# A change to a kernel

A Trainium2 kernel in raw Bass. Each change is traced through the code before it is run; then its result is given, and at the end why.

## The inputs

The reference program's inputs, by name, type and shape:

~~~text
L0_attn_x: float32 [1, 2048, 256]
L0_attn_w_qkv: float32 [768, 256]
L0_attn_w_out: float32 [256, 256]
L0_ffn_rg_w: float32 [16, 256]
L0_ffn_ru_w: float32 [16, 256]
L0_ffn_extra_scale: float32 [16]
L0_ffn_extra_bias: float32 [16]
L0_ffn_Wg: float32 [16, 176, 256]
L0_ffn_Wu: float32 [16, 176, 256]
L0_ffn_Wd: float32 [16, 256, 176]
L0_ffn_Sg: float32 [352, 256]
L0_ffn_Su: float32 [352, 256]
L0_ffn_Sd: float32 [256, 352]
L0_c: float32 [1, 256]
L0_wmod: float32 [256, 1536]
~~~

## The kernel

This version passes the check below. Parts that the changes do not touch are left out, as marked.

~~~python
from contextlib import ExitStack
import concourse.bass as bass
from concourse import mybir
P = 128
S_LEN, D = 2048, 256
HEADS, DH = 16, 16
CH = 64
KD = D // P
TILES = S_LEN // P
GROUPS = TILES // 2
NE, TOPK, FI = 16, 4, 176
FH = FI // 2
# ... lines 13 to 16 left out
BIG = 2.0 ** 100
HALF = 2 * DH
VALID = 3 * HALF
MASKS = 2 * (CH - 1)
WIN = 3 * CH
CAP = S_LEN + P
STEPS = (S_LEN * TOPK + NE * (P - 1)) // P
ONE_V = 2 * DH
VC = ONE_V + 1
WIDE = 3
UNROLL, STEPS_RUN = 24, STEPS
# ... lines 28 to 34 stand in the diff
IDS = D + NE
HI_IN_TAIL, HI_AHEAD, LO_AHEAD = 11, 13, 5
LOW_STEPS = (0, 1, 3, 4, 5, 7, 8, 9, 11, 12, 13)
PLACES = TOPK * S_LEN
LD = 3 * 16
# ... lines 40 to 47 left out
    eng.nop(nofuse=True)
# ... lines 49 to 55 left out
def runs(n, low, high=None):
    return not isinstance(n, int) or (n >= low and (high is None or n <= high))
class Chain:
    def __init__(self, eng, sem, base):
        self.eng, self.sem, self.base, self.k = eng, sem, base, 0
    def mark(self, ins):
        ins.then_inc(self.sem, 1)
        self.k += 1
        return self
    def wait(self, is_plain=False):
        self.eng.wait_ge(self.sem, self.base + self.k)
# ... lines 67 to 73 left out
def inverse_std(eng, ch, mv, nw, rs, nm):
    v, y, a, b = [nw[:, i, :] for i in range(4)]
    ch.mark(eng.tensor_scalar(v, mv[:, :, 1], EPS, None, ALU.add)).wait()
    ch.mark(eng.tensor_scalar(y.bitcast(I32), v.bitcast(I32), -0.5, float(0x5F3759DF), ALU.mult, ALU.add)).wait()
    for i in range(3):
        ch.mark(eng.scalar_tensor_tensor(out=a, in0=y, scalar=-0.5, in1=y, op0=ALU.mult, op1=ALU.mult)).wait()
        ch.mark(eng.tensor_tensor(b, a, v, ALU.mult)).wait()
        to = rs[:, :] if i == 2 else y
        ch.mark(eng.scalar_tensor_tensor(out=to, in0=b, scalar=1.5, in1=y, op0=ALU.add, op1=ALU.mult)).wait()
    ch.mark(eng.scalar_tensor_tensor(out=nm[:, :], in0=mv[:, :, 0], scalar=-1.0, in1=rs[:, :], op0=ALU.mult, op1=ALU.mult))
def load_queries(eng, T, g, loaded):
    for r in range(3):
        rows = T["q_scr"][g, r % 2].rearrange("m c (d h) x -> (c d) m (h x)", d=DH)
        eng.dma_start(T["QC"][r * HALF:(r + 1) * HALF].rearrange("p (m h) j x -> p m (h j x)", m=2).bitcast(F32), rows).then_inc(loaded, 16)
def load_keys(eng, T, g, par, m, loaded):
    hs = slice(m * HEADS // 2, (m + 1) * HEADS // 2)
    for r in range(3):
        rows = T["k_scr"][g, r // 2, m].rearrange("c (d h) x -> (c d) (h x)", d=DH)
        eng.dma_start(T["K2"][par][r * HALF:(r + 1) * HALF, hs, :].rearrange("p h x -> p (h x)").bitcast(F32), rows).then_inc(loaded, 16)
# ... lines 93 to 96 left out
def store_rows(eng, T, g, u):
    eng.wait_ge(T["qk_lo"], 4 * g + 4)
    eng.dma_start(T["q_scr"][g].rearrange("l m c p x -> p (l m c) x"),
                  T["q_ev"][u].rearrange("p l m (c x) -> p (l m c) x", c=2).bitcast(F32)).then_inc(T["qk_st"][u], 16)
    eng.dma_start(T["k_scr"][g].rearrange("l m c p x -> p (l m c) x"),
                  T["k_ev"][u].rearrange("p l m (c x) -> p (l m c) x", c=2).bitcast(F32)).then_inc(T["qk_st"][u], 16)
def values(eng, T, bank, g, j, halves):
    u, hT, w_hl = g % 2, T["hT"], T["w_hl"]
    win = slice(CH * j, CH * (j + 2))
# ... lines 106 to 110 left out
def keep_values(eng, T, bank, g, j):
    eng.wait_ge(T["v_mm"], 2 * g + j + 1)
    plain(eng)
    eng.activation(T["VW"][:, bass.ds(HEADS * (2 * g + j), HEADS), 0:2 * DH].rearrange("p h (w d) -> p w h d", w=2),
                   bank.rearrange("p (w h d) -> p w h d", w=2, h=HEADS), ACT.Copy).then_inc(T["v_ev"], 1)
def split_hi(eng, T, e):
    eng.activation(T["gu_hi"][:, e, :], T["raw"][:, e, 0:W_GU], ACT.Copy).then_inc(T["w_hi2"], 1)
    eng.activation(T["dn_hi"][0:FH, e, :], T["raw"][0:FH, e, W_GU:W_EXP], ACT.Copy).then_inc(T["w_hi2"], 1)
def fill_up(nc, eng, A, T, low, high):
    for e in range(low, high):
        row = eng.value_load(T["pad_i"][0:1, e:e + 1])
        row = nc.s_assert_within(row, 0, NE * CAP, skip_runtime_bounds_check_because="a count of at most 2048 rows")
        eng.dma_start(T["xs_scr"][bass.ds(row, P), :], A["pads"][e * P:(e + 1) * P, :]).then_inc(T["pad_st"], 16)
def load_raw(eng, A, T, low, high, loaded):
    at = slice(low, high)
    eng.dma_start(T["raw"][:, at, 0:W_GU], A["egu"][:, at].rearrange("p e k x -> p e (k x)")).then_inc(loaded, 16)
    eng.dma_start(T["raw"][0:FH, at, W_GU:W_EXP], A["ed"][:, at].rearrange("p e k x -> p e (k x)")).then_inc(loaded, 16)
def project_qkv(nc, A, T, ctx, own):
# ... lines 129 to 132 left out
    def sem(name):
        return own.enter_context(nc.semaphore(name))
    def sems(name, n):
        return [sem(f"{name}{i}") for i in range(n)]
    ident, iota_e, mod, VW, K2, MM = [T[x] for x in ("ident", "iota_e", "mod", "VW", "K2", "MM")]
    mask_key, mask_qry, tri, r_hl, esc, wo_hl = [T[x] for x in ("mask_key", "mask_qry", "tri", "r_hl", "esc", "wo_hl")]
    q_scr, k_scr = T["q_scr"], T["k_scr"]
    lent_used = [0]
    def lent(*shape):
        at, size = lent_used[0], shape[0] * shape[1] * (shape[2] if len(shape) > 2 else 1)
        lent_used[0] = at + size
        flat = T["lent"][:, at:at + size]
# ... lines 145 to 156 left out
    mk_raw = sb("mk_raw", [MASKS + 1, 2, P])
# ... lines 158 to 160 left out
    x_in = [x_low[:, 0], x_low[:, 1], x_high[:, 0], x_high[:, 1]]
# ... lines 162 to 164 left out
    ln_rs = sb("ln_rs", [P, 3, 5])
    ln_nm = sb("ln_nm", [P, 3, 5])
    xn_f = sb("xn_f", [P, 3, D])
    m_raw = T["m_raw"]
    xn = lent(2, D)
    h_t = lent(2, D)
    h = sb("h", [P, 2, D])
    q_ev, k_ev = [], []
    for at in (0, FIRST * W_EXP - 4 * (2 * P + 2 * WIN)):
        for ev, width in ((q_ev, 2 * P), (k_ev, 2 * WIN)):
            ev.append(T["lent"][:, at:at + 4 * width].bitcast(F32R).rearrange("p (l m x) -> p l m x", l=2, m=2))
            at += 4 * width
    TH = [pb(f"TH{i}", [P, 512]) for i in range(2)]
    QB = [pb(f"QB{i}", [P, 512]) for i in range(4)]
    VB = [pb(f"VB{i}", [P, 512]) for i in range(2)]
    c_ld, wm_ld, w_ld, k_ld, e_ld = sem("c_ld"), sems("wm_ld", 2), sem("w_ld"), sem("k_ld"), sem("e_ld")
    id_ld, wo_ld, vb_cp, r_hi, no_row = sem("id_ld"), sem("wo_ld"), sem("vb_cp"), sem("r_hi"), sem("no_row")
    c_exp, c_dve, c_col_done = sem("c_exp"), sem("c_dve"), sem("c_col_done")
    mod_mm, mod_cp, gate_dve = sem("mod_mm"), sem("mod_cp"), sem("gate_dve")
    w_hi, w_lo, wo_dve, wo_hi, wo_lo, cst = [sem(x) for x in ("w_hi", "w_lo", "wo_dve", "wo_hi", "wo_lo", "cst")]
# ... lines 185 to 191 stand in the diff
    v_mm, v_ev = sem("v_mm"), sem("v_ev")
    T.update(valid_set=valid_set, k_ld=k_ld, e_ld=e_ld, z_st=z_st, cst=cst, mod_cp=mod_cp, wo_lo=wo_lo, qk_lo=qk_lo, qk_st=qk_st,
             q0_ld=q0_ld, k0_ld=k0_ld, k1_ld=k1_ld, v_mm=v_mm, v_ev=v_ev, q_ev=q_ev, k_ev=k_ev, h1_ready=h1_ready)
    block = T["block"]
    x_t = A["x"].rearrange("(c n q) d -> n c q d", c=2, n=TILES)
    def for_groups(eng, body):
        for g in range(GROUPS):
            body(g, g % 2, g // 2)
    @block.sync
    def _(eng):
        eng.dma_start(c_in[:, :], A["c"]).then_inc(c_ld, 16)
        def load_in(g):
            for c in range(2):
                first = c * (S_LEN // 2) + g * P
                eng.dma_start(x_in[g % 4][c * CH:(c + 1) * CH], A["x"][first:first + P, :].rearrange("(j q) d -> q j d", j=2)
# ... lines 207 to 214 stand in the diff
        eng.dma_start(tri_raw[:, :, :], A["tris"]).then_inc(k_ld, 16)
        eng.dma_start(w_raw[:, :, 3 * D:4 * D], A["wo"]).then_inc(wo_ld, 16)
        eng.dma_start(iota_e[:, :, :], A["iotas"]).then_inc(k_ld, 16)
        eng.dma_start(T["half"][:, :], A["halves"]).then_inc(k_ld, 16)
        eng.dma_start(T["ids"][:, :], A["ids"]).then_inc(z_st, 16)
        eng.dma_start(T["steps_c"][:, :], A["steps"]).then_inc(z_st, 16)
        eng.wait_ge(ln1_act, 2)
        load_in(3)
        eng.dma_start(r_raw[:, :, 0:NE], A["rg"]).then_inc(e_ld, 16)
        eng.dma_start(r_raw[:, :, NE:2 * NE], A["ru"]).then_inc(e_ld, 16)
        eng.dma_start(esc[:, 0, :], A["escale"].partition_broadcast(P)).then_inc(e_ld, 16)
        eng.dma_start(esc[:, 1, :], A["ebias"].partition_broadcast(P)).then_inc(e_ld, 16)
        eng.wait_ge(ln1_act, 4)
        load_in(4)
# ... lines 229 to 239 stand in the diff
            if g == GROUPS - 4:
                for m in range(2):
                    load_keys(eng, T, 0, 0, m, k0_ld)
            if g == GROUPS - 3:
                eng.wait_ge(qk_st[1], 32)
                for m in range(2):
                    load_keys(eng, T, 1, 1, m, k1_ld)
        for_groups(eng, group)
    @block.scalar
    def _(eng):
# ... lines 250 to 266 stand in the diff
        def w_high(j):
            eng.wait_ge(w_ld, 48)
            eng.activation(w_hl[:, :, 0, j * D:(j + 1) * D], w_raw[:, :, j * D:(j + 1) * D], ACT.Copy).then_inc(w_hi, 1)
        def h_hi(g, par, tiles):
            eng.wait_ge(th1_mm, g + 2)
# ... lines 272 to 274 left out
            v = TH[par][:, :].rearrange("p (j k c q) -> p j k c q", j=2, k=KD, c=2)
            for j in tiles:
                eng.activation(hT[:, par, :, 0, :, CH * (1 + j):CH * (2 + j)], v[:, j], ACT.Copy).then_inc(hT_hi, 1)
        eng.wait_ge(ln1_dve, L1_FRONT)
# ... lines 279 to 295 stand in the diff
                    eng.wait_ge(qk_st[u], 32 * i)
                eng.wait_ge(qk_mm, 4 * g + j + 1)
# ... lines 298 to 303 stand in the diff
                eng.wait_ge(k_ld, 64)
                eng.wait_ge(valid_set, 4)
                eng.wait_ge(q0_ld, LD)
            if GROUPS - 3 <= g < GROUPS - 1:
                c = g - (GROUPS - 3)
                eng.activation(T["Q2"][0][:, :, c, :], T["QC"][:, :, 0, :], ACT.Copy,
                               scale=T["half"][0:VALID + 1, c:c + 1]).then_inc(T["q_spread"], 1)
            if g < GROUPS - 1:
                for j in range(2):
                    keep_values(eng, T, VB[j][:, :], g, j)
            if 1 <= g <= 2:
                eng.wait_ge(k_ld, 64)
                eng.activation(MM[g - 1][0:MASKS, :].rearrange("p (h x) -> p h x", h=HEADS),
                               mk_raw[0:MASKS, 1:2, :].broadcast_to([MASKS, HEADS, P]), ACT.Copy).then_inc(cst, 1)
            if g == 3:
                eng.activation(mask_key[:, :], mk_raw[:, 0, :], ACT.Copy).then_inc(cst, 1)
                eng.activation(mask_qry[:, :], mk_raw[0:MASKS, 1, :], ACT.Copy).then_inc(cst, 1)
                eng.activation(tri[:, :, :], tri_raw[:, :, :], ACT.Copy).then_inc(cst, 1)
            if g == 4:
                eng.wait_ge(e_ld, 64)
                eng.activation(r_hl[:, :, 0, :], r_raw[:, :, :], ACT.Copy).then_inc(r_hi, 1)
            if isinstance(g, int) and g == GROUPS - 3:
                eng.wait_ge(wo_dve, KD)
                eng.activation(wo_hl[:, :, 0, :], w_raw[:, :, 3 * D:4 * D], ACT.Copy).then_inc(wo_hi, 1)
# ... lines 328 to 350 stand in the diff
            if runs(g, 2):
                eng.wait_ge(v_mm, 2 * g - 2)
            plain(eng)
            a = hT[:, par].rearrange("p k l c x -> p (k l c) x")
# ... lines 355 to 374 stand in the diff
        def f(ap):
            return ap.bitcast(F32)
        eng.memset(ones_f[:, :], 1.0).then_inc(c_dve, 1)
        ch = Chain(eng, c_dve, 1)
        eng.wait_ge(c_exp, 1)
        ch.mark(eng.tensor_scalar(c_tmp[:, 1, :], c_tmp[:, 0, :], 1.0, None, ALU.add)).wait()
        ch.mark(eng.reciprocal(c_tmp[:, 2, :], c_tmp[:, 1, :])).wait()
        ch.mark(eng.tensor_tensor(c_tmp[:, 3, :], c_in[:, :], c_tmp[:, 2, :], ALU.mult)).wait()
        for k in range(KD):
            eng.tensor_scalar(c_col[:, k, :], ones_f[:, :], c_tmp[:, 3, k:k + 1], None, ALU.mult).then_inc(c_col_done, 1)
        def stats(tiles, at, base):
            n = len(tiles)
            ch = Chain(eng, ln1_dve, base)
            if base:
                ch.wait()
            plain(eng)
            for j, x in enumerate(tiles):
                ch.mark(eng.bn_stats(ln_st[:, j, :], x))
            ch.wait(True)
            for j in range(n):
# ... lines 395 to 407 stand in the diff
                              f(w_hl[:, :, 0, j * D:(j + 1) * D]), ALU.subtract).then_inc(w_lo, 1)
        def h_lo(g, par, tiles):
            v = TH[par][:, :].rearrange("p (j k c q) -> p j k c q", j=2, k=KD, c=2)
            eng.wait_ge(hT_hi, 2 * g + 3 if g else 2)
            for j in tiles:
# ... lines 413 to 429 stand in the diff
        eng.tensor_tensor(hT[:, 0, :, 1, :, 0:CH], TH[1][:, D:2 * D].rearrange("p (k c q) -> p k c q", k=KD, c=2),
                          f(hT[:, 0, :, 0, :, 0:CH]), ALU.subtract).then_inc(hT_lo, 1)
        w_low(1)
        w_low(2)
        def gate(i):
            raw = m_raw[:, 3 * i, :]
            ch = Chain(eng, gate_dve, 5 * i)
            if i:
                ch.wait()
            eng.wait_ge(vb_cp, 2)
            ch.mark(eng.tensor_scalar(g_tmp[:, 2, :], raw, -1.0, 0.25, ALU.mult, ALU.max))
            ch.mark(eng.tensor_scalar(g_tmp[:, 1, :], raw, 0.0, 2.0, ALU.is_ge, ALU.mult)).wait()
            ch.mark(eng.tensor_tensor(g_tmp[:, 0, :], raw, g_tmp[:, 2, :], ALU.max)).wait()
# ... lines 443 to 460 stand in the diff
                eng.wait_ge(r_hi, 1)
                eng.tensor_tensor(r_hl[:, :, 1, :], r_raw[:, :, :], f(r_hl[:, :, 0, :]), ALU.subtract).then_inc(cst, 1)
        def group(g, u, i):
            for j, ev in enumerate((q_ev[u], q_ev[u], k_ev[u], k_ev[u])):
                eng.wait_ge(qk_hi, 4 * g + j + 1)
                eng.tensor_tensor(ev[:, 1, j % 2, :], QB[j][:, 0:ev.shape[3]], f(ev[:, 0, j % 2, :]), ALU.subtract).then_inc(qk_lo, 1)
            if runs(g, 0, GROUPS - 2):
# ... lines 468 to 471 left out
            if isinstance(g, int) and g == GROUPS - 2:
# ... lines 473 to 476 left out
    def _(eng):
        def modulation(b, bank):
            for k in range(KD):
                mm = eng.matmul(bank[:, :], c_col[:, k, :], wmod[:, k, 2 * D * b:2 * D * (b + 1)], start=(k == 0),
                                stop=(k == KD - 1))
            mm.then_inc(mod_mm, 1)
        def transpose_h(g, par, tiles):
            eng.wait_ge(h1_ready, g + 2)
            if runs(g, 1):
                eng.wait_ge(hT_lo, 2 * g + 1 if g == 1 else 2 * g - 1)
            for j in tiles:
                for k in range(KD):
                    o = (2 * j + k) * P
                    mm = eng.transpose(TH[par][:, o:o + P], h[:, j, k * P:(k + 1) * P], ident[:, :])
            mm.then_inc(th1_mm, 1)
# ... lines 492 to 502 stand in the diff
        transpose_h(0, 0, (0, 1))
        eng.wait_ge(mod_cp, 2)
        def group(g, u, i):
            eng.wait_ge(hT_lo, 2 * g + 3)
            if g:
                eng.wait_ge(carry, g)
            for j in range(4):
# ... lines 510 to 514 left out
                if j < 2:
                    dst = QB[j][:, 0:2 * P].rearrange("p (c x) -> p c x", c=2)
                    src = [[hT[:, u, k, hl, :, CH:WIN] for hl in range(2)] for k in range(KD)]
                else:
                    dst = QB[j][:, 0:2 * WIN]
                    src = [[hT[:, u, k, hl, :, :] for hl in range(2)] for k in range(KD)]
# ... lines 521 to 526 stand in the diff
                elif j == 0:
                    eng.wait_ge(vb_cp, 2)
                    eng.wait_ge(w_lo, 3)
                values(eng, T, VB[j], g, j, (0, 1)).then_inc(v_mm, 1)
        for_groups(eng, group)
def attention_and_routing(nc, A, T, ctx, own):
# ... lines 533 to 536 left out
    def sem(name):
        return own.enter_context(nc.semaphore(name))
    def sems(name, n):
        return [sem(f"{name}{i}") for i in range(n)]
    ident, iota_e, mod, VW, QC, K2, MM = [T[x] for x in ("ident", "iota_e", "mod", "VW", "QC", "K2", "MM")]
    mask_key, mask_qry, tri, r_hl, esc, wo_hl = [T[x] for x in ("mask_key", "mask_qry", "tri", "r_hl", "esc", "wo_hl")]
# ... lines 543 to 578 left out
    X, Y = pb("X", [P, 512]), pb("Y", [P, 512])
# ... lines 580 to 582 left out
    first, xres_ld = sem("first"), sems("xres_ld", 4)
    q_ld, keys_ld, q_spread, kv_zero = sem("q_ld"), sems("keys_ld", 2), T["q_spread"], sem("kv_zero")
    s_mm, s_red, mt_mm, mt_cp = sem("s_mm"), sem("s_red"), sem("mt_mm"), sem("mt_cp")
    mm_ld = sems("mm_ld", 2)
    st_mm, exp_done, pv_mm, nrm = sem("st_mm"), sem("exp_done"), sem("pv_mm"), sem("nrm")
    to_mm, oT_hi, oT_lo, out_mm, res_done = sem("to_mm"), sem("oT_hi"), sem("oT_lo"), sem("out_mm"), sem("res_done")
    ln2_dve, ln2_act, ln2_mod, h2_ready = [sem(x) for x in ("ln2_dve", "ln2_act", "ln2_mod", "h2_ready")]
    th2_mm, h2T_hi, h2T_lo = sem("th2_mm"), sem("h2T_hi"), sem("h2T_lo")
    x1_st, h2_st = sems("x1_st", 4), sems("h2_st", 2)
    r_mm, r_act, r_dve, r_pool, rank_mm, p_dve = [sem(x) for x in ("r_mm", "r_act", "r_dve", "r_pool", "rank_mm", "p_dve")]
    cnt_mm, cnt_cp, tb, col_mm, step_tab = [sem(x) for x in ("cnt_mm", "cnt_cp", "tb", "col_mm", "step_tab")]
# ... lines 594 to 600 left out
    def modulate(eng, p, sent):
        eng.wait_ge(ln2_act, 2 * p + 2)
        if runs(p, 1):
            eng.wait_ge(h2_ready, p)
        eng.tensor_tensor(h2t[:, :, :], xn2[:, :, :], mod[:, 3:4, :].broadcast_to([P, 2, D]), ALU.mult).then_inc(ln2_mod, 1)
        eng.wait_ge(ln2_mod, p + 1)
        if sent is not None:
            eng.wait_ge(h2_st[p % 2], 32 * sent + 32)
            for j in range(2):
                eng.wait_ge(disp[2 * (p % 2) + j], 16 * TOPK * sent + 16)
        eng.tensor_tensor(h2[:, slots(p), 0:D], h2t[:, :, :], mod[:, 2:3, :].broadcast_to([P, 2, D]), ALU.add).then_inc(h2_ready, 1)
    def weights(eng, g, n):
# ... lines 613 to 617 left out
        c.mark(eng.tensor_tensor(rw[:, 0], rt[:, 7, :, :], esc[:, 0:1, :].broadcast_to([P, 2, NE]), ALU.mult)).wait(True)
        c.mark(eng.tensor_scalar(rw[:, 1], rw[:, 0], 1.0, None, ALU.add)).wait()
        c.mark(eng.tensor_tensor(h2[:, slots(g), D:IDS], mask_e[:, par].bitcast(F32), rw[:, 1], ALU.mult))
        c.mark(eng.tensor_tensor(pl[:, 0], k_of[1], k_of[3], ALU.add))
        c.mark(eng.tensor_tensor(pl[:, 1], k_of[2], k_of[3], ALU.add)).wait(True)
        c.mark(eng.tensor_tensor(pl[:, 2], pl[:, 0], T["ids"][:, bass.ds(n, 2)].unsqueeze(2).broadcast_to([P, 2, NE]), ALU.add)).wait()
# ... lines 624 to 626 left out
        assert c.k == RP_OPS
    @block.sync
    def _(eng):
# ... lines 630 to 633 left out
        def load_res(n, t):
# ... lines 635 to 637 left out
            for c in range(2):
                eng.dma_start(x_res[c * CH:(c + 1) * CH, t, :], x_t[n, c]).then_inc(xres_ld[t], 16)
        def put_max(n, p2):
# ... lines 641 to 644 left out
            eng.dma_start(MM[p2][MASKS:MASKS + 1, :].bitcast(F32).rearrange("o (h x) -> o h x", h=HEADS),
                          mT[:, p2, :].bitcast(F32)).then_inc(mm_ld[p2], 16)
        def keep_x1(n, t):
            eng.wait_ge(res_done, n + 1)
            plain(eng)
            for c in range(2):
                r = c * (S_LEN // 2) + n * CH
                eng.dma_start(T["x1_scr"][r:r + CH, :], x1[c * CH:(c + 1) * CH, t, :]).then_inc(x1_st[t], 16)
        def keep_h2(p, u):
            eng.wait_ge(h2_ready, p + 1)
            plain(eng)
            for c in range(2):
                r = c * (S_LEN // 2) + p * P
                eng.dma_start(T["h2_scr"][r:r + P, :].rearrange("(a q) d -> q a d", a=2),
                              h2[c * CH:(c + 1) * CH, slots(p), 0:D]).then_inc(h2_st[u], 16)
        def queries_in(g):
            eng.wait_ge(q_spread, 4 * g)
            if not isinstance(g, int):
# ... lines 663 to 669 left out
        def tile(n, t, e, i):
# ... lines 671 to 677 left out
            if n == 0:
                store_rows(eng, T, GROUPS - 1, 1)
            if t % 2 == 1 and runs(n, 0, TILES - 4):
                queries_in(e + 2)
            if runs(n, 1):
                keep_x1(n - 1, (t - 1) % 4)
            if t % 2 == 1 and runs(n, 3):
                keep_h2(e - 1, (t // 2 + 1) % 2)
            if n == 0:
                eng.wait_ge(T["qk_st"][0], 32 * (GROUPS // 2))
            if n == 2:
                eng.wait_ge(T["qk_st"][1], 32 * (GROUPS // 2))
                eng.wait_ge(st_mm, 8)
            if isinstance(n, int) and n < 4:
                for x in range(FIRST // 4 * n, FIRST // 4 * (n + 1)):
                    eng.dma_start(T["raw"][:, x, 0:W_GU], A["egu"][:, x].rearrange("p k x -> p (k x)")).then_inc(T["w_first"], 16)
                    eng.dma_start(T["raw"][0:FH, x, W_GU:W_EXP], A["ed"][:, x].rearrange("p k x -> p (k x)")).then_inc(T["w_first"], 16)
        each_tile(tile)
        keep_x1(LAST, 3)
        keep_h2(PAIRS - 1, 1)
        eng.wait_ge(tb, TB_PAD)
        fill_up(nc, eng, A, T, 0, 11)
# ... lines 700 to 705 left out
    def _(eng):
        def max_out(n, e, p2):
# ... lines 708 to 710 left out
            eng.activation(mT[:, p2, :], Y[0:HEADS, 0:P], ACT.Copy).then_inc(mt_cp, 1)
        def o_hi(m):
            eng.wait_ge(to_mm, m + 1)
            eng.activation(oT[:, 0, :, :], Y[:, 0:D].rearrange("p (k x) -> p k x", k=KD), ACT.Copy).then_inc(oT_hi, 1)
        def normalise_x1(p, u):
            eng.wait_ge(ln2_dve, L2_OPS * (p + 1))
# ... lines 717 to 721 left out
        def h2_hi(p):
            eng.wait_ge(th2_mm, p + 1)
            eng.activation(h2T[:, 0], X[:, :].rearrange("p (a k x) -> p a k x", a=2, k=KD), ACT.Copy).then_inc(h2T_hi, 1)
        def router_exp(g, part):
            if part == 0:
                eng.wait_ge(r_mm, g + 1)
                v = X[:, 0:4 * NE].rearrange("p (a u x) -> p a u x", a=2, u=2)
# ... lines 729 to 732 left out
        def spread(n, t, c, count):
# ... lines 734 to 737 left out
            eng.activation(q2_of(n, t)[:, :, c, :], QC[:, :, t % 2, :], ACT.Copy, scale=half[0:VALID + 1, c:c + 1]).then_inc(q_spread, 1)
# ... lines 739 to 743 left out
        eng.wait_ge(T["h1_ready"], GROUPS + 1)
        for c in range(2):
            spread(1, 1, c, None)
        keep_values(eng, T, O[:, 0, :], GROUPS - 1, 0)
        max_out(0, 0, 0)
        eng.wait_ge(mt_cp, 1)
        eng.dma_start(MM[0][MASKS:MASKS + 1, :].bitcast(F32).rearrange("o (h x) -> o h x", h=HEADS),
                      mT[:, 0, :].bitcast(F32)).then_inc(mm_ld[0], 16)
        keep_values(eng, T, O[:, 1, :], GROUPS - 1, 1)
# ... lines 753 to 782 left out
        load_raw(eng, A, T, FIRST, FIRST + 4, T["w_rest"])
        load_raw(eng, A, T, FIRST + 4, NE - 1, T["w_rest"])
# ... lines 785 to 787 left out
        eng.wait_ge(T["w_first"], 32 * FIRST)
# ... lines 789 to 795 left out
        for e in range(4, FIRST):
# ... lines 797 to 800 left out
        for e in range(FIRST, HI_IN_TAIL):
            split_hi(eng, T, e)
    @block.gpsimd
    def _(eng):
        eng.nop(nofuse=True).then_inc(r_pool, RP_OPS)
        eng.wait_ge(T["mod_cp"], 4)
# ... lines 807 to 821 left out
        def tile(n, t, e, i):
            if isinstance(n, int) and n == 2:
                eng.wait_ge(st_mm, 8)
                eng.memset(K2[0][VALID:VALID + 1, :, 0:CH].bitcast(F32), 0.0).then_inc(kv_zero, 1)
                eng.wait_ge(kv_zero, 1)
            if t % 2 == 1:
                if runs(n, 3):
                    modulate(eng, e - 1, n // 4 - (t == 1) if n >= 7 else None)
# ... lines 830 to 843 left out
    def _(eng):
        def f(ap):
            return ap.bitcast(F32)
        def row_max(n, p2, q):
# ... lines 848 to 850 left out
            eng.tensor_reduce(neg_m[:, p2, 4 * q:4 * q + 4], SB[q % 2][:, :].rearrange("p (h x) -> p h x", h=4),
                              AX.X, ALU.max, negate=True).then_inc(s_red, 1)
        def normalise(m):
# ... lines 854 to 859 left out
            for c in range(2):
                r = slice(c * CH, (c + 1) * CH)
                eng.tensor_tensor(o_n[r, :].rearrange("p (b h d) -> p b h d", b=2, h=8), v[r, :, :, c * DH:(c + 1) * DH],
                                  rden[r, :, :].unsqueeze(3).broadcast_to([CH, 2, 8, DH]), ALU.mult).then_inc(nrm, 1)
# ... lines 864 to 874 left out
        def moments(m, tm, p):
            a = tm % 2
            ch = Chain(eng, ln2_dve, L2_OPS * p + 2 * a)
            if runs(p, 1) or a:
                ch.wait()
            eng.wait_ge(res_done, m + 1)
            plain(eng)
            ch.mark(eng.bn_stats(ln_st[:, a, :], x1[:, tm, :])).wait(True)
            ch.mark(eng.bn_aggr(ln_mv[:, a, :], ln_st[:, a, :]))
        def deviations(p):
            ch = Chain(eng, ln2_dve, L2_OPS * p + 4)
            if runs(p, 1):
                eng.wait_ge(ln2_act, 2 * p)
            ch.wait()
# ... lines 889 to 896 left out
        def route_scores(g):
# ... lines 898 to 902 left out
            c.mark(eng.tensor_tensor(rt[:, 3, :, :], v[:, :, 0, :], rt[:, 2, :, :], ALU.mult)).wait()
            c.mark(eng.tensor_tensor(rt[:, 4, :, :], v[:, :, 1, :], rt[:, 3, :, :], ALU.mult)).wait()
            c.mark(eng.scalar_tensor_tensor(out=rt[:, 9, :, :], in0=rt[:, 4, :, :], scalar=-1.0, in1=rt[:, 4, :, :],
                                            op0=ALU.mult, op1=ALU.max)).wait()
            c.mark(eng.tensor_reduce(r_sm[:, 0, :], rt[:, 9, :, :], AX.X, ALU.max, negate=True)).wait()
            c.mark(eng.tensor_tensor(rt[:, 5, :, :], rt[:, 9, :, :], b3(r_sm[:, 0, :]), ALU.add))
            assert c.k == 7
        def route_probs(g):
            c = Chain(eng, r_dve, R_OPS * g + 7)
            eng.wait_ge(r_act, 2 * g + 2)
            c.mark(eng.tensor_reduce(r_sm[:, 1, :], rt[:, 6, :, :], AX.X, ALU.add)).wait()
            c.mark(eng.reciprocal(r_sm[:, 2, :], r_sm[:, 1, :])).wait()
            eng.wait_ge(r_pool, RP_OPS * g + 1)
            c.mark(eng.tensor_tensor(rt[:, 7, :, :], rt[:, 6, :, :], b3(r_sm[:, 2, :]), ALU.mult)).wait()
            c.mark(eng.tensor_tensor(rt[:, 8, :, :], rt[:, 7, :, :], esc[:, 1:2, :].broadcast_to([P, 2, NE]), ALU.add))
            assert c.k == 4
        def route_choice(g, par):
# ... lines 920 to 927 left out
            c.mark(eng.tensor_scalar(pk[:, par, :, 0:TOPK], top8i[:, :, 0:TOPK], 1.0, None, ALU.mult)).wait()
            c.mark(eng.tensor_tensor(onehot[:, par], pk[:, par, :, 0:TOPK].unsqueeze(3).broadcast_to([P, 2, TOPK, NE]),
                                     iota_e[:, 0:1, :].unsqueeze(1).broadcast_to([P, 2, TOPK, NE]), ALU.is_equal)).wait()
            eng.wait_ge(rank_mm, g + 1)
            with nc.allow_low_precision(reason="zeros and ones"):
                c.mark(eng.tensor_reduce(mask_e[:, par], onehot[:, par].rearrange("p a k x -> p a x k"), AX.X, ALU.add)).wait()
# ... lines 934 to 936 left out
        def take_ranks(g, bank):
# ... lines 938 to 941 left out
            eng.tensor_tensor(rank_f[:, :, :], v, iota_e[:, 1:2, :].broadcast_to([P, 2, NE]), ALU.add).then_inc(p_dve, 1)
        def place(g):
# ... lines 944 to 946 left out
            c.mark(eng.tensor_tensor(ohs[:, :, :, :], onehot[:, par], rank_f[:, :, :].unsqueeze(2).broadcast_to([P, 2, TOPK, NE]),
                                     ALU.mult)).wait()
            c.mark(eng.tensor_reduce(pk[:, par, :, TOPK:2 * TOPK], ohs[:, :, :, :], AX.X, ALU.add)).wait()
# ... lines 950 to 954 left out
        def steps_table():
# ... lines 956 to 967 left out
            c.mark(eng.tensor_reduce(tab[:, 5, :], tab2[:, 0], AX.X, ALU.add)).wait()
            c.mark(eng.tensor_scalar(n_t, tab[:, 5, :], 1.0, None, ALU.max))
            c.mark(eng.tensor_tensor(tab2[:, 1], over(e_row, False), over(e_row, True), ALU.is_le)).wait()
            c.mark(eng.tensor_tensor(tab2[:, 0], tab2[:, 1], over(n_t, False), ALU.mult)).wait()
            c.mark(eng.tensor_reduce(cum, tab2[:, 0], AX.X, ALU.add)).wait()
# ... lines 973 to 975 left out
            c.mark(eng.tensor_reduce(col[:, 0:1], tab[:, 5, :], AX.X, ALU.add)).wait()
            c.mark(eng.tensor_scalar(tab[:, 7, :], e_row, col[:, 0:1], None, ALU.is_equal)).wait()
            c.mark(eng.tensor_tensor(tab[:, 6, :], tab[:, 7, :], shift, ALU.mult)).wait()
            c.mark(eng.tensor_reduce(col[:, 4:5], tab[:, 6, :], AX.X, ALU.add)).wait()
            c.mark(eng.scalar_tensor_tensor(out=col[:, 5:6], in0=part, scalar=float(P), in1=col[:, 4:5], op0=ALU.mult, op1=ALU.add))
            c.mark(eng.tensor_scalar(col[:, 6:7], col[:, 0:1], float(NE), float(NE * CAP), ALU.is_ge, ALU.mult)).wait()
# ... lines 982 to 991 left out
        def tile(n, t, e, i):
# ... lines 993 to 1019 left out
            if not even and n >= 5:
                take_ranks(e - 2, X)
# ... lines 1022 to 1031 left out
        modulate(eng, PAIRS - 1, None)
# ... lines 1033 to 1047 left out
    def _(eng):
        def keys(par, head, j):
            return K2[par][:, head, CH * j:CH * (j + 2)]
        def queries(n, t, head):
            return q2_of(n, t)[:, head].rearrange("p c x -> p (c x)")
        def scores(n, t, q):
# ... lines 1054 to 1057 left out
            eng.matmul(bank[:, :].rearrange("p (h x) -> p h x", h=4), mask_qry[:, :],
                       mask_key[0:MASKS, :].unsqueeze(1).broadcast_to([MASKS, 4, P]), start=True, stop=True)
# ... lines 1060 to 1063 left out
        def scores_t(n, t, q):
# ... lines 1065 to 1068 left out
            eng.matmul(bank[:, :], mask_key[:, :], MM[p2][:, 4 * P * q:4 * P * (q + 1)], start=True, stop=True)
# ... lines 1070 to 1073 left out
        def weigh(n, q):
            eng.wait_ge(exp_done, 4 * n + q + 1)
            for hh in range(4):
                head = 4 * q + hh
                at = (head % 8) * VC
                mm = eng.matmul(O[:, head // 8, at:at + WIDE * VC], prob[:, q, hh * P:(hh + 1) * P],
                                VW[:, bass.ds(HEADS * n + head, WIDE), :].rearrange("p h x -> p (h x)"), start=True, stop=True)
            mm.then_inc(pv_mm, 1)
        def transpose_max(n, p2):
            eng.wait_ge(s_red, 4 * n + 4)
            eng.transpose(Y[0:HEADS, 0:P], neg_m[:, p2, :], ident[:, :]).then_inc(mt_mm, 1)
        def transpose_o(m):
            eng.wait_ge(nrm, 3 * m + 3)
            for k in range(KD):
                mm = eng.transpose(Y[:, k * P:(k + 1) * P], o_n[:, k * P:(k + 1) * P], ident[:, :])
# ... lines 1089 to 1093 left out
        def transpose_h2(p):
            eng.wait_ge(h2_ready, p + 1)
            for a in range(2):
                for k in range(KD):
                    o = (2 * a + k) * P
                    mm = eng.transpose(X[:, o:o + P], h2[:, slots(p).start + a, k * P:(k + 1) * P], ident[:, :])
            mm.then_inc(th2_mm, 1)
        def router(g):
            eng.wait_ge(h2T_lo, g + 1)
            for a in range(2):
                mm = three(eng, X[:, a * 2 * NE:(a + 1) * 2 * NE],
# ... lines 1105 to 1112 left out
        eng.nop(nofuse=True).then_inc(rank_mm, 1)
# ... lines 1114 to 1116 left out
        eng.wait_ge(T["qk_lo"], 4 * GROUPS - 2)
        scores(0, 0, 0)
        scores(0, 0, 1)
        eng.wait_ge(T["v_ev"], 2 * GROUPS - 3)
        values(eng, T, O[:, 0, :], GROUPS - 1, 0, (0, 1)).then_inc(T["v_mm"], 1)
        scores(0, 0, 2)
        scores(0, 0, 3)
        eng.wait_ge(T["v_ev"], 2 * GROUPS - 2)
        values(eng, T, O[:, 1, :], GROUPS - 1, 1, (0,))
        transpose_max(0, 0)
        values(eng, T, O[:, 1, :], GROUPS - 1, 1, (1,)).then_inc(T["v_mm"], 1)
# ... lines 1128 to 1133 stand in the diff
            par, p2, m = (t // 2) % 2, t % 2, n - 1
            even, n1, t1 = t % 2 == 0, n + 1, (t + 1) % 4
            more = runs(n, 0, TILES - 2)
            eng.wait_ge(mm_ld[p2], 16 * e + 16)
            if n == 0:
                eng.wait_ge(T["qk_lo"], 4 * GROUPS)
                eng.wait_ge(T["v_ev"], 2 * GROUPS)
# ... lines 1141 to 1168 left out
            if not even and runs(n, 5):
                ranks(e - 2, par, X)
            weigh(n, 3)
            if runs(n, 0, TILES - 3):
# ... lines 1173 to 1177 left out
                if isinstance(n, int) and n == 2:
# ... lines 1179 to 1197 left out
        for a in range(2):
            mm = eng.matmul(TB[1][0:1, a * P:(a + 1) * P], entry_c[:, a:a + 1], ident[:, :], start=True, stop=True)
        mm.then_inc(col_mm, 1)
def experts_and_output(nc, A, T, out, ctx, own):
# ... lines 1202 to 1205 left out
    def sem(name):
        return own.enter_context(nc.semaphore(name))
    def sems(name, n):
        return [sem(f"{name}{i}") for i in range(n)]
    ident, step_i, gb, raw, lo, h2 = [T[x] for x in ("ident", "step_i", "gb", "raw", "lo", "h2")]
# ... lines 1211 to 1232 left out
    sgu_ld, sdn_ld, w_last = sem("sgu_ld"), sem("sdn_ld"), sem("w_last")
    w_rest, pad_st = T["w_rest"], T["pad_st"]
    sh_hi, sh_lo, sdn_gb, h_zero = sem("sh_hi"), sem("sh_lo"), sem("sdn_gb"), sem("h_zero")
    gu_lo, dn_lo = sem("gu_lo"), sem("dn_lo")
    xs_ld = sems("xs_ld", 4)
    xt_mm, xT_hi2, xT_lo2 = sem("xt_mm"), sem("xT_hi2"), sem("xT_lo2")
    gu_mm, silu, gated = sem("gu_mm"), sem("silu"), sem("gated")
    ht_mm, aT_hi, aT_lo = sem("ht_mm"), sem("aT_hi"), sem("aT_lo")
    y_mm, y_out, picked = sem("y_mm"), sem("y_out"), sem("picked")
    sent = T["sent"]
    four_ld, add_ld, fold, z_fold = sems("four_ld", TILES // 2), sems("add_ld", 4), sem("fold"), sem("z_fold")
    z_late, final, o_out = sem("z_late"), sem("final"), sem("o_out")
# ... lines 1245 to 1252 left out
    def dn_of(tensor, e, k):
        at = W_GU if tensor is lo else 0
        return tensor[0:FH, bass.ds(e, 1), at + k * D:at + (k + 1) * D].rearrange("p o x -> p (o x)")
# ... lines 1256 to 1261 left out
    def load_add(eng, q):
        at = slice(4 * q, 4 * q + 4)
        eng.dma_start(to_add[:, at, :], T["x1_scr"].rearrange("(p n) d -> p n d", p=P)[:, at, :]).then_inc(add_ld[q], 16)
    def load_planes(eng, g):
        at = slice(2 * g, 2 * g + 2)
        eng.dma_start(planes[:, at], ys[0:PLACES, :].rearrange("(p n k) d -> p n k d", p=P, k=TOPK)[:, at]).then_inc(four_ld[g], 16)
    @block.sync
    def _(eng):
# ... lines 1270 to 1294 left out
        def store_out(g):
            at = slice(2 * g, 2 * g + 2)
            eng.dma_start(out.rearrange("(p n) d -> p n d", p=P)[:, at, :], to_add[:, at, :]).then_inc(o_out, 16)
# ... lines 1298 to 1306 left out
    def _(eng):
        def x_hi(w, p2):
# ... lines 1309 to 1311 left out
            eng.activation(xT[:, p2, 0, :, :], XT[p2][:, 0:D].rearrange("p (k x) -> p k x", k=KD), ACT.Copy).then_inc(xT_hi2, 1)
# ... lines 1313 to 1317 left out
        def a_hi(w, p2, rows, k):
# ... lines 1319 to 1321 left out
            eng.activation(aT[0:rows, p2, 0, 0:k, :], HT[p2][0:rows, 0:k * P].rearrange("p (k x) -> p k x", k=k),
                           ACT.Copy).then_inc(aT_hi, 1)
# ... lines 1324 to 1327 left out
        def pick(s, r):
            entry = step_entry(eng, 1, s, NE - 1)
            eng.activation(coef[:, r:r + 1], x_st[:, r % 4, bass.ds(D + entry, 1)], ACT.Copy)
            eng.activation(ids_st[:, r:r + 1], x_st[:, r % 4, bass.ds(IDS + entry, 1)].bitcast(I32), ACT.Copy).then_inc(picked, 1)
        for s in range(2):
            pick(s, s)
        def step(s, r, i, first, last):
# ... lines 1335 to 1345 left out
            if isinstance(s, int) and NS - 4 <= s < NS - 2:
                k = s - (NS - 4)
                eng.wait_ge(sgu_ld, 16)
                eng.activation(sgu_hi[:, k, :, :], sgu_raw[:, k, :, :], ACT.Copy).then_inc(sh_hi, 1)
            if isinstance(s, int) and s == NS - 2:
                eng.wait_ge(sdn_gb, 1)
                eng.activation(sdn_hi[:, :, :], sdn_raw[:, :, :], ACT.Copy).then_inc(sh_hi, 1)
# ... lines 1353 to 1410 left out
    def _(eng):
# ... lines 1412 to 1419 left out
        def gating(w, p2, up, width):
# ... lines 1421 to 1423 left out
            eng.tensor_tensor(h_act[:, p2, 0:width], up, g_act[:, p2, 0:width], ALU.mult).then_inc(gated, 1)
        def y_gate(s, r, i):
# ... lines 1426 to 1429 left out
            eng.scalar_tensor_tensor(out=results(r % 8), in0=YP[r % 2][:, 0:D], scalar=coef[:, r:r + 1], in1=gb[:, :],
                                     op0=ALU.mult, op1=ALU.mult).then_inc(y_out, 1)
# ... lines 1432 to 1440 left out
        def add_kept(g, part):
            at = slice(2 * g, 2 * g + 2)
# ... lines 1443 to 1585 left out
def program(nc, A, out):
    with ExitStack() as keep:
        T = {}
# ... lines 1589 to 1600 left out
        T["sent"] = [keep.enter_context(nc.semaphore(f"sent{p}")) for p in range(2)]
# ... lines 1602 to 1609 left out
        at = KD * 6 * D
        T["hT"] = gu_place[:, at:at + 8 * KD * WIN].rearrange("p (b k l c x) -> p b k l c x", b=2, k=KD, l=2, c=2)
        at = 4 * q_size
        T["MM"] = [gu_place[0:MASKS + 1, at:at + HEADS * P]]
        at = at + HEADS * P
# ... lines 1615 to 1621 left out
        raw = place.enter_context(nc.sbuf_tensor("raw", [P, NE, W_EXP], F32))
# ... lines 1623 to 1629 left out
        with ExitStack() as shared:
# ... lines 1631 to 1635 left out
            T["MM"].append(shared.enter_context(nc.sbuf_tensor("MM_1", [MASKS + 1, HEADS * P], F32R)))
# ... lines 1637 to 1644 left out
        T["lo"] = keep.enter_context(nc.sbuf_tensor("lo", [P, NE, W_EXP], F32R))
# ... lines 1646 to 1697 left out
    A = {name[3:]: nc.dram_tensor(name, a.shape, mybir.dt.from_np(a.dtype), kind="ExternalInput").ap()
         for name, a in arrays.items()}
# ... lines 1700 to 1703 left out
~~~

## The check

Each version is built for the chip and then run in the instruction-level simulator with its race detector on. The run must end, and the outputs must be finite and agree with the reference within bounds. A version can fail by a data race, a semaphore race, a deadlock, NaN or inf, wrong values, a read of memory that it has not written, or a refusal by the build. The simulator fills memory that was never written with NaN and refuses most reads of bytes that still belong to an earlier tile. The race detector takes semaphore waits and drains, with what follows from them, as order. Queue order serves between TensorE's matmuls and transposes, except in the row-tile case below; on another engine it does not order a compute instruction's write after an earlier compute instruction's read, whatever the distance. It also counts as data races, when nothing orders them, two engines on one PSUM bank and 32-partition quadrant, reads included; two matmuls from different row tiles of one tiling mode into one bank and quadrant; and two Pool instructions in which different Q7 cores both read or both write the same 16 partitions, the cores being counted from each operand's start partition. A wait on an engine's compute instruction covers its earlier compute instructions. Most reads of SBUF or PSUM bytes last written under another tensor's name are refused, padding included.

## Change 1, to the kernel above

~~~diff
--- before.py
+++ after.py
@@ -28,7 +28,7 @@
 FIRST = NE // 2
 W_GU, W_DN = KD * 2 * FI, 2 * D
 TB_PAD, TB_COL = 2, 20
-L1_FRONT, L1_OPS, L2_OPS = 22, 20, 16
+L1_FRONT, L1_PAIR, L1_OPS, L2_OPS = 18, 16, 20, 16
 R_OPS, P_OPS, RP_OPS = 20, 4, 9
 W_EXP = W_GU + W_DN
 HW = D + 2 * NE
@@ -185,7 +185,7 @@
     valid_set, z_st = sem("valid_set"), sem("z_st")
     xin_ld = sems("xin_ld", 4)
     ln1_dve, ln1_act, ln1_mod, h1_ready = [sem(x) for x in ("ln1_dve", "ln1_act", "ln1_mod", "h1_ready")]
-    f_mod, f_dve = sem("f_mod"), sem("f_dve")
+    f_mod = sem("f_mod")
     th1_mm, hT_hi, hT_lo, carry = sem("th1_mm"), sem("hT_hi"), sem("hT_lo"), sem("carry")
     qk_mm, qk_hi, qk_lo, qk_st = sem("qk_mm"), sem("qk_hi"), sem("qk_lo"), sems("qk_st", 2)
     q0_ld, k0_ld, k1_ld = sem("q0_ld"), sem("k0_ld"), sem("k1_ld")
@@ -207,8 +207,8 @@
                               ).then_inc(xin_ld[g % 4], 16)
         load_in(0)
         eng.dma_start(x_in[3][CH:P, 1, :], x_t[TILES - 1, 0]).then_inc(xin_ld[3], 16)
+        eng.dma_start(ident[:, :], A["ident"]).then_inc(id_ld, 16)
         load_in(1)
-        eng.dma_start(ident[:, :], A["ident"]).then_inc(id_ld, 16)
         eng.wait_ge(xin_ld[1], 32)
         load_in(2)
         eng.dma_start(mk_raw[:, :, :], A["masks"]).then_inc(k_ld, 16)
@@ -229,11 +229,11 @@
         eng.wait_ge(ln1_act, 6)
         load_in(5)
         def group(g, u, i):
-            if 1 <= g <= 2:
-                eng.wait_ge(ln1_act, 2 * g + 6)
-                load_in(g + 5)
             if g < GROUPS - 1:
                 store_rows(eng, T, g, u)
+            if g < 2:
+                eng.wait_ge(ln1_act, 2 * g + 8)
+                load_in(g + 6)
             if g == GROUPS - 5:
                 eng.wait_ge(qk_st[0], 32)
                 load_queries(eng, T, 0, q0_ld)
@@ -250,17 +250,15 @@
         eng.dma_start(wmod[:, :, 0:2 * D], A["wmod"][:, :, 0:2 * D]).then_inc(wm_ld[0], 16)
         eng.wait_ge(c_ld, 16)
         eng.activation(c_tmp[:, 0, :], c_in[:, :], ACT.Exp, scale=-1.0).then_inc(c_exp, 1)
+        eng.wait_ge(xin_ld[0], 32)
         for j, w in enumerate(("wq", "wk", "wv")):
             eng.dma_start(w_raw[:, :, j * D:(j + 1) * D], A[w]).then_inc(w_ld, 16)
-        eng.wait_ge(xin_ld[1], 32)
         eng.dma_start(wmod[:, :, 2 * D:6 * D], A["wmod"][:, :, 2 * D:6 * D]).then_inc(wm_ld[1], 16)
         def normalise_x(g):
-            at, to = (0, 2 * g + 1) if g < 2 else (1 + g // 2 % 2, 2 * (g % 2))
-            eng.wait_ge(ln1_dve, L1_FRONT + L1_OPS * (g // 2))
-            if g == 1:
-                eng.wait_ge(h1_ready, 2)
-            if g >= 2:
-                eng.wait_ge(ln1_mod, g - 1)
+            at, to = (0, 1) if g == 0 else (1, 0) if g == 1 else (1 + g // 2 % 2, 2 * (g % 2))
+            eng.wait_ge(ln1_dve, L1_FRONT + (L1_PAIR if g else 0) + L1_OPS * (g // 2))
+            if g:
+                eng.wait_ge(ln1_mod, g)
             for j in range(2):
                 eng.activation(xn[:, j, :], x_in[g % 4][:, j, :], ACT.Identity, bias=ln_nm[:, at, to + j:to + j + 1],
                                scale=ln_rs[:, at, to + j:to + j + 1]).then_inc(ln1_act, 1)
@@ -279,17 +277,13 @@
         eng.activation(xn_f[:, 0, :], x_in[3][:, 1, :], ACT.Identity, bias=ln_nm[:, 0, 0:1],
                        scale=ln_rs[:, 0, 0:1]).then_inc(ln1_act, 2)
         normalise_x(0)
-        w_high(0)
+        for j in range(3):
+            w_high(j)
+        normalise_x(1)
         h_hi(0, 0, (0, 1))
         eng.wait_ge(th1_mm, 1)
         eng.activation(hT[:, 0, :, 0, :, 0:CH], TH[1][:, D:2 * D].rearrange("p (k c q) -> p k c q", k=KD, c=2),
                        ACT.Copy).then_inc(hT_hi, 1)
-        w_high(1)
-        normalise_x(1)
-        w_high(2)
-        for b in range(2):
-            eng.wait_ge(mod_mm, 2 + b)
-            eng.activation(m_raw[:, 2 * b:2 * b + 2, :].rearrange("p a d -> p (a d)"), VB[b][:, :], ACT.Copy).then_inc(vb_cp, 1)
         def group(g, u, i):
             for j, ev in enumerate((q_ev[u], q_ev[u], k_ev[u], k_ev[u])):
                 if j == 0 and g >= 2:
@@ -298,6 +292,10 @@
                 eng.activation(ev[:, 0, j % 2, :], QB[j][:, 0:ev.shape[3]], ACT.Copy).then_inc(qk_hi, 1)
             if runs(g, 0, GROUPS - 2):
                 h_hi(g + 1, 1 - u, (0, 1))
+            if g == 0:
+                for b in range(2):
+                    eng.wait_ge(mod_mm, 2 + b)
+                    eng.activation(m_raw[:, 2 * b:2 * b + 2, :].rearrange("p a d -> p (a d)"), VB[b][:, :], ACT.Copy).then_inc(vb_cp, 1)
             if runs(g, 0, GROUPS - 3):
                 normalise_x(g + 2)
             if g == GROUPS - 3:
@@ -328,23 +326,20 @@
         for_groups(eng, group)
     @block.gpsimd
     def _(eng):
-        def valid_rows(g):
-            eng.wait_ge(h1_ready, g + 4)
-            if g == 0:
-                eng.memset(K2[0][VALID:VALID + 1, :, CH:WIN].bitcast(F32), 0.0).then_inc(valid_set, 1)
-            elif g == 1:
-                eng.memset(K2[0][VALID:VALID + 1, :, 0:CH].bitcast(F32), -BIG).then_inc(valid_set, 1)
-            elif g == 2:
-                eng.memset(T["QC"][VALID:VALID + 1, :, :, :].bitcast(F32), 1.0).then_inc(valid_set, 1)
-            else:
-                eng.memset(K2[1][VALID:VALID + 1, :, :].bitcast(F32), 0.0).then_inc(valid_set, 1)
-            eng.wait_ge(valid_set, g + 1)
+        eng.memset(x_in[3][0:CH, 1, :], 0.0).then_inc(no_row, 1)
+        eng.memset(K2[0][VALID:VALID + 1, :, CH:WIN].bitcast(F32), 0.0).then_inc(valid_set, 1)
+        eng.memset(K2[0][VALID:VALID + 1, :, 0:CH].bitcast(F32), -BIG).then_inc(valid_set, 1)
+        eng.memset(T["QC"][VALID:VALID + 1, :, :, :].bitcast(F32), 1.0).then_inc(valid_set, 1)
+        eng.memset(K2[1][VALID:VALID + 1, :, :].bitcast(F32), 0.0).then_inc(valid_set, 1)
+        eng.wait_ge(valid_set, 4)
+        eng.wait_ge(no_row, 1)
         def modulate(g):
             eng.wait_ge(ln1_act, 2 * g + 4)
             eng.wait_ge(h1_ready, g + 1)
             eng.tensor_tensor(h_t[:, :, :], xn[:, :, :], mod[:, 1:2, :].broadcast_to([P, 2, D]), ALU.mult).then_inc(ln1_mod, 1)
-            eng.wait_ge(ln1_mod, g)
-            eng.wait_ge(th1_mm, g + 1)
+            eng.wait_ge(ln1_mod, g + 1)
+            if g:
+                eng.wait_ge(th1_mm, g + 1)
             eng.tensor_tensor(h[:, :, :], h_t[:, :, :], mod[:, 0:1, :].broadcast_to([P, 2, D]), ALU.add).then_inc(h1_ready, 1)
         def carry_on(g, par):
             eng.wait_ge(hT_lo, 2 * g + 1)
@@ -355,20 +350,18 @@
             b = hT[:, 1 - par].rearrange("p k l c x -> p (k l c) x")
             last = b[:, :, 2 * CH:3 * CH]
             eng.tensor_scalar(a[:, :, 0:CH], last.bitcast(F32), 1.0, None, ALU.mult).then_inc(carry, 1)
-        eng.memset(x_in[3][0:CH, 1, :], 0.0).then_inc(no_row, 1)
         eng.wait_ge(mod_cp, 2)
         eng.wait_ge(ln1_act, 2)
         eng.tensor_tensor(xn_f[:, 1, :], xn_f[:, 0, :], mod[:, 1, :], ALU.mult).then_inc(f_mod, 1)
         eng.wait_ge(f_mod, 1)
         eng.tensor_tensor(xn_f[:, 2, :], xn_f[:, 1, :], mod[:, 0, :], ALU.add).then_inc(h1_ready, 1)
+        modulate(0)
         modulate(1)
         def group(g, u, i):
             if runs(g, 0, GROUPS - 2):
                 carry_on(g + 1, 1 - u)
             if runs(g, 0, GROUPS - 3):
                 modulate(g + 2)
-            if g < 4:
-                valid_rows(g)
         for_groups(eng, group)
     @block.vector
     def _(eng):
@@ -395,13 +388,13 @@
                 ch.mark(eng.bn_aggr(ln_mv[:, j, :], ln_st[:, j, :]))
             ch.wait()
             inverse_std(eng, ch, ln_mv[:, 0:n], ln_nw[:, :, 0:n], ln_rs[:, at, 0:n], ln_nm[:, at, 0:n])
-            assert ch.k == (L1_OPS if base else L1_FRONT)
+            assert ch.k == {2: L1_PAIR, 3: L1_FRONT, 4: L1_OPS}[n]
         def stats_of_two(g):
             for b in range(2):
                 eng.wait_ge(xin_ld[(g + b) % 4], 32 * (g // 4 + 1) + (16 if (g + b) % 4 == 3 else 0))
-            if g == 6:
-                eng.wait_ge(ln1_act, 10)
-            stats([x_in[(g + b) % 4][:, j, :] for b in range(2) for j in range(2)], 1 + g // 2 % 2, L1_FRONT + L1_OPS * (g // 2 - 1))
+            if g >= 4:
+                eng.wait_ge(ln1_act, {4: 6, 6: 10}[g])
+            stats([x_in[(g + b) % 4][:, j, :] for b in range(2) for j in range(2)], 1 + g // 2 % 2, L1_FRONT + L1_PAIR + L1_OPS * (g // 2 - 1))
         def w_low(j):
             eng.wait_ge(w_hi, j + 1)
             eng.tensor_tensor(w_hl[:, :, 1, j * D:(j + 1) * D], w_raw[:, :, j * D:(j + 1) * D],
@@ -413,17 +406,14 @@
                 eng.tensor_tensor(hT[:, par, :, 1, :, CH * (1 + j):CH * (2 + j)], v[:, j],
                                   f(hT[:, par, :, 0, :, CH * (1 + j):CH * (2 + j)]), ALU.subtract).then_inc(hT_lo, 1)
         eng.wait_ge(no_row, 1)
-        for b in (0, 3, 1):
-            eng.wait_ge(xin_ld[b], 16 if b == 3 else 32)
-        stats([x_in[3][:, 1, :]] + [x_in[b][:, j, :] for b in range(2) for j in range(2)], 0, 0)
+        eng.wait_ge(xin_ld[0], 32)
+        eng.wait_ge(xin_ld[3], 16)
+        stats([x_in[3][:, 1, :]] + [x_in[0][:, j, :] for j in range(2)], 0, 0)
         eng.wait_ge(mod_mm, 1)
         eng.tensor_scalar(mod[:, 1, :], QB[0][:, D:2 * D], 1.0, None, ALU.add).then_inc(mod_cp, 1)
         eng.tensor_scalar(mod[:, 0, :], QB[0][:, 0:D], 1.0, None, ALU.mult).then_inc(mod_cp, 1)
-        eng.wait_ge(ln1_act, 4)
-        eng.wait_ge(mod_cp, 2)
-        eng.tensor_tensor(h_t[:, :, :], xn[:, :, :], mod[:, 1:2, :].broadcast_to([P, 2, D]), ALU.mult).then_inc(f_dve, 1)
-        eng.wait_ge(f_dve, 1)
-        eng.tensor_tensor(h[:, :, :], h_t[:, :, :], mod[:, 0:1, :].broadcast_to([P, 2, D]), ALU.add).then_inc(h1_ready, 1)
+        eng.wait_ge(xin_ld[1], 32)
+        stats([x_in[1][:, j, :] for j in range(2)], 1, L1_FRONT)
         w_low(0)
         h_lo(0, 0, (0, 1))
         eng.wait_ge(hT_hi, 3)
@@ -443,18 +433,18 @@
             eng.scalar_tensor_tensor(out=(gate_a[:, :], T["gb"][:, :])[i], in0=g_tmp[:, 1, :], scalar=-1.0,
                                      in1=g_tmp[:, 0, :], op0=ALU.add, op1=ALU.mult).then_inc(gate_dve, 2)
         def constants(g):
-            if g == 1:
+            if g == 2:
                 gate(0)
-            elif g == 2:
+            elif g == 4:
                 eng.wait_ge(wo_ld, 16)
                 eng.wait_ge(gate_dve, 5)
                 for k in range(KD):
                     eng.tensor_tensor(w_raw[:, k, 3 * D:4 * D], w_raw[:, k, 3 * D:4 * D], gate_a[:, :], ALU.mult).then_inc(wo_dve, 1)
                 eng.tensor_scalar(mod[:, 2, :], m_raw[:, 1, :], 1.0, None, ALU.mult).then_inc(mod_cp, 1)
                 eng.tensor_scalar(mod[:, 3, :], m_raw[:, 2, :], 1.0, None, ALU.add).then_inc(mod_cp, 1)
-            elif g == 4:
+            elif g == 5:
                 gate(1)
-            elif g == 5:
+            elif g == 6:
                 eng.wait_ge(gate_dve, 10)
                 eng.memset(VW[:, 0:TILES * HEADS, ONE_V:VC], 1.0).then_inc(cst, 1)
                 eng.memset(VW[:, TILES * HEADS:, :], 0.0).then_inc(cst, 1)
@@ -492,11 +482,8 @@
         eng.wait_ge(c_col_done, 2)
         eng.wait_ge(wm_ld[0], 16)
         modulation(0, QB[0])
-        eng.wait_ge(wm_ld[1], 16)
-        modulation(1, VB[0])
-        modulation(2, VB[1])
         eng.wait_ge(id_ld, 16)
-        eng.wait_ge(h1_ready, 2)
+        eng.wait_ge(h1_ready, 1)
         for k in range(KD):
             mm = eng.transpose(TH[1][:, D + k * P:D + (k + 1) * P], xn_f[:, 2, k * P:(k + 1) * P], ident[:, :])
         mm.then_inc(th1_mm, 1)
@@ -521,6 +508,10 @@
                 three(eng, dst, [(w_hl[:, k, 0, cols], w_hl[:, k, 1, cols], *src[k]) for k in range(KD)]).then_inc(qk_mm, 1)
             if runs(g, 0, GROUPS - 2):
                 transpose_h(g + 1, 1 - u, (0, 1))
+            if g == 0:
+                eng.wait_ge(wm_ld[1], 16)
+                modulation(1, VB[0])
+                modulation(2, VB[1])
             for j in range(2 if g < GROUPS - 1 else 0):
                 if runs(g, 1):
                     eng.wait_ge(v_ev, 2 * g + j - 1)
@@ -1128,6 +1119,9 @@
         eng.wait_ge(q_spread, 4)
         for q in range(4):
             scores(1, 1, q)
+        for i in range(4):
+            eng.matmul(X[:, :].rearrange("p (h x) -> p h x", h=4), mask_qry[:, :],
+                       mask_key[0:MASKS, :].unsqueeze(1).broadcast_to([MASKS, 4, P]), start=True, stop=True)
         eng.wait_ge(mt_cp, 1)
         transpose_max(1, 1)
         def tile(n, t, e, i):
~~~

### Trace

**Step 1. The hunks in order.**
- Constants: L1_FRONT goes from 22 to 18, and L1_PAIR = 16 is new.
- Semaphore `f_dve` is dropped.
- Sync: the `ident` load moves before `load_in(1)`.
- Sync `group`: `store_rows` comes first, then `load_in(g + 6)` for g < 2 with wait `2 * g + 8`.
- Scalar preamble: waits on `xin_ld[0]` instead of `xin_ld[1]`. `normalise_x` has new indices, and waits on `ln1_mod` g.
- Scalar start: three `w_high`, then `normalise_x(1)`. The VB copies (`vb_cp`) leave the preamble.
- Scalar `group`: the VB copies into `m_raw` run at g == 0, after `qk_hi` and `h_hi(1)`.
- Pool: memsets come first, and `modulate(0)` moves here from Vector.
- Vector: `stats` splits into 3 + 2 + 4 tiles. The `constants` slots move.
- TensorE: modulations 1 and 2 move into group 0. The f transpose waits on `h1_ready` 1.
- Attention: four extra matmuls go into bank X.

**Step 2. Chain counts.** `inverse_std` marks 1 + 1 + 9 + 1 = 12. With 2n for bn_stats and bn_aggr, n = 2 gives 16, n = 3 gives 18, n = 4 gives 20. The assert's dictionary agrees. Bases are 0→18, 18→34, 34→54, 54→74, 74→94. `normalise_x` waits for 18 (g=0), 34 (g=1), 54 (g=2, 3), 74 (g=4, 5) and 94 (g=6, 7). All of them match.

**Step 3. Are ln_rs rows overwritten too early?** Row 0 holds f and g=0. Row 1 holds g=1 at columns 0, 1. Row 2 holds g=2, 3. `stats_of_two(4)` rewrites row 1 and waits for `ln1_act` 6, which is f (2) + g0 (2) + g1 (2). `stats_of_two(6)` rewrites row 2 and waits for 10, which covers g=2 and g=3. Closed by `{4: 6, 6: 10}[g]`.

**Step 4. The xn, h_t, h handoff.** The scalar writes xn for g=0, giving `ln1_act` 4. Pool's `modulate(0)` waits for 4 and for `h1_ready` 1, writes h_t (`ln1_mod` 1), waits for it, and writes h (`h1_ready` 2). `transpose_h(0)` waits for 2. `normalise_x(1)` waits for `ln1_mod` 1 before it overwrites xn. `modulate(1)` waits for `ln1_act` 6 and then `th1_mm` 2, which follows the f transpose (1) and `transpose_h(0)` (2). For g=7, `ln1_mod` 7 means modulate(6) has read xn. No gap is left, and the first trips have no waiting cycle: `normalise_x(1)` needs Pool and the pair stats, and neither needs `h_hi(0)`.

**Step 5. x_in reloads.** Load 6 goes to slot 2, whose reader `normalise_x(2)` ends at `ln1_act` 8; the wait at g=0 is 8. Load 7 goes to slot 3 with wait 10, the end of g=3. The f row in slot 3 was read before `ln1_act` 2. Sync now first waits for `qk_lo` 4 and 8, which group 0 and 1 work supplies. Where `stats_of_two(6)` is called is left out.

**Step 6. The moved VB modulation, by bank.** TensorE writes VB[0] and VB[1] after `transpose_h(1)` in group 0. The scalar reads them after `mod_mm` 2 and 3. `values` for j=0 waits for `vb_cp` 2. `gate(0)` waits for `vb_cp` 2 as well. The banks are ordered.

**Step 7. The moved modulation, by SBUF operand.** It reads `wmod[:, k, 2D*b:2D*(b+1)]` for b = 1, 2. Which writers could touch those bytes by then? wmod's allocation is in the left-out lines 145 to 156, so the printed users of the lent area have to narrow it down. `lent_used = [0]`, and `lent` slices `T["lent"][:, at:at + size]` from element 0. The evacuation buffers ignore the counter: `for at in (0, FIRST * W_EXP - 4 * (2 * P + 2 * WIN))`. W_GU = 704, W_EXP = 1216, FIRST * W_EXP = 9728, and each pair is 4 * (256 + 384) = 2560. So q_ev[0] is [0:1024], k_ev[0] is [1024:2560], and set 1 is [7168:9728].

xn and h_t are lent after the left-out ones, and both live through group 5 while q_ev[0] is rewritten. They must therefore begin at 2560 or later. Whatever was lent first fills at least 2560 elements and must be dead when the scalar first writes q_ev[0].

**Step 8. What can fill that space?** w_raw (2048) holds `wo` at 3D:4D of each k until group 6, so it cannot be there. The x_in tiles reload until load 7. c_col, ones_f and c_tmp are far too small. wmod is KD * 6D = 3072 elements and, before this change, was dead by group 0. One sum fits exactly: wmod 3072 + x_low 1024 + w_raw 2048 + xn 512 + h_t 512 = 7168, the start of set 1. The order of those is inferred, but wmod is the only large tensor that can lie under [0:2560].

**Step 9. Which waits protected it?** Before, the scalar ran `eng.wait_ge(mod_mm, 2 + b)` for both b ahead of `group(0)`. All wmod reads were then complete before the first `ev[:, 0, j % 2, :]` write. The removed block carried that order. Now scalar group 0 runs for j = 0..3: wait `qk_mm` j+1, then write q_ev[0] or k_ev[0]. Only after those and `h_hi(1)` comes `wait_ge(mod_mm, 2 + b)`. TensorE reads wmod only after the fourth `qk_mm` increment and `transpose_h(1)`.

With wmod at 0, k=0 for b=1 reads elements 512 to 1535. The scalar writes k_ev[0] high parts at [1024:1408] and [1408:1792]. Vector writes q_ev[0] low parts at [512:1024] after `qk_hi`. The `qk_mm` waits do not order these writes against the later matmuls, and TensorE's printed waits before the modulation (`h1_ready`, `hT_lo`, `wm_ld[1]`) do not cover k_ev's evacuation.

**Step 10. The DMA as second party.** The load `wmod[:, :, 2 * D:6 * D]` signals `wm_ld[1]`, which only TensorE waits for, after qk of group 0. The scalar writes to the same bytes are not ordered after that load either. In the old code `mod_mm` 3 implied it. Either order leaves conflicting accesses, and the modulation then also reads overwritten weights: finite but wrong.

**Step 11. The remaining places.** Pool memsets write K2, QC and x_in[3] before any load or stats of those rows; stats waits for `no_row` 1, and the scalar for `valid_set` 4. `constants`: `wo_dve` is made at g=4, the scalar waits at g=5, and `gate(1)` at 5 precedes the `gate_dve` 10 wait at 6. The extra X matmuls read mask_qry and mask_key as the `scores` matmuls do. Who last touched that bank physically stands in left-out lines.

**Step 12. Weighing.** The counters, statistics and handoffs hold. The fault is the lost order between wmod and the evacuation buffers lent over it. The simulator's detector should report the unordered write and read (or write and load) in group 0, before any value is compared. The remaining doubt is that wmod's placement is deduced, not printed. The forecast is a data race.

Verdict before the run: it fails with a data race (chance of passing: 12 in 100).

### Result

The version failed with a data race.

~~~text
RaceCondition: Single-core race (core 0)
WRITE(raw) without proper synchronization with prior op WRITE(raw) that updates wm_ld1 to 16, but this WRITE only waited on wm_ld1 >= 0. The prior op is SDMA packets on HWDGE queue of Activation (qActDynamicHW) engines 0,1,2,3,4,5,6,7,8,9,10,11,12,13,14,15 (#4 on engine 0).
Prior Instruction I-135 : ACT DMACopy out=[dt.float32@raw_set+512:[[19456, 128], [1536, 2], [1, 1024]]] in=[dt.float32@in_wmod_set+512:[[1536, 256], [1, 1], [1, 1024]]] queue=qActDynamicHW mode=Copy oob_is_err=True cce_op=AluOpType.bypass single_packet=False ant_dge_precooked=False  update:S[wm_ld1]+=16
Current Instruction I-529 : DVE TensorTensor wait:S[qk_hi]>=1 out=[dt.float32r@raw_set+512:[[19456, 128], [1, 256]]] in=[dt.float32@QB0_set:[[512, 128], [1, 256]], dt.float32@raw_set:[[19456, 128], [1, 256]]] op=AluOpType.subtract  update:S[qk_lo]++1
~~~

## Trying a fix

Steps 7 to 10 found this. I-529 writes `q_ev[0]`'s low part at raw+512, inside the span that I-135 loads there under `wm_ld1`. Waiting for `mod_mm` 3 before scalar's first evacuation covers load and matmul reads; `qk_hi` hands that order to Vector.

~~~diff
--- before.py
+++ after.py
@@ -286,4 +286,6 @@
                        ACT.Copy).then_inc(hT_hi, 1)
         def group(g, u, i):
+            if g == 0:
+                eng.wait_ge(mod_mm, 3)
             for j, ev in enumerate((q_ev[u], q_ev[u], k_ev[u], k_ev[u])):
                 if j == 0 and g >= 2:
~~~

`mod_mm` 3 follows TensorE's wait on `wm_ld[1]` and both modulations, so every group 0 evacuation comes after them. TensorE reaches it through `transpose_h(1)`, whose `h1_ready` 3 and `hT_lo` 3 come from preamble work, so no printed wait closes a cycle. The left-out waits before the group 0 products are likely about weights or later groups. A second fault around the moved memsets or bank X could still appear, but none shows in the printed lines. Chance of passing: 86 in 100.

The patched version passed the check.

The pass confirms that `mod_mm` 3 ahead of the first evacuation closes the race without a deadlock; the patched version was not run on a chip. It cures the fault and keeps modulations 1 and 2 in group 0. It gives up the overlap of the scalar's group 0 evacuations, and the stores behind them, with the late `wmod` load and matmuls. The forecast guessed at left-out waits before the group 0 products.

## Why change 1 failed

A wait on the DMA's semaphore, direct or through an engine that has waited, orders a later write after the load; the Trainium skill's DMA page says that only the full count of 16 means that all data landed.

Before the change ACT waited for `mod_mm` 2 and 3 ahead of `group(0)`, and TensorE had waited for `wm_ld[1]` before those matmuls.

A chip would likely be harmed (not run): a late load can overwrite q values before their store, or the modulation matmuls read evacuated q and k as weights.

The trace in hindsight. The forecast was right. Step 9 decided it: the removed block had carried the order. Step 10 named the load as second party, but with the scalar's writes; the reported writer is DVE, since ACT's q writes are [0:256] and [256:512], outside the load. ACT's k writes, from 1024 on, do overlap the load, so step 10 holds as well.

Step 9 has a false range: "k=0 for b=1 reads elements 512 to 1535". The slice for b=1 is 512 to 1023; 1024 to 1535 belongs to b=2.

Steps 7 and 8 rested on left-out allocation lines; the message confirms `wmod` at element 0, though not the rest of the 7168 sum. The patched version keeps the extra X matmuls and the `stats_of_two` calls, which settles the doubts of steps 11 and 5 for the simulator.

To carry over. When a block with a semaphore wait moves later in a queue, list every buffer that its wait had released, aliases in a lent area included, and check the first writes and reads of them that now run ahead of it on that engine and on engines that follow it.
